# A change to a kernel

A Trainium2 kernel in raw Bass. Each change is traced through the code before it is run; then its result is given, and at the end why.

## The inputs

From the reference program:

~~~python
kernel_name = 'mk_hybrid_d2_jaxref_r8_0ae144'
~~~

The reference program's inputs, by name, type and shape:

~~~text
L0_attn_a_hidden_states: float32 [8, 256, 256]
L0_attn_a_Wq: float32 [2048, 256]
L0_attn_a_Wk: float32 [2048, 256]
L0_attn_a_Wv: float32 [2048, 256]
L0_attn_a_Wg: float32 [2048, 256]
L0_attn_a_Wo: float32 [256, 2048]
L0_attn_a_Ws1: float32 [16, 256]
L0_attn_a_Ws2: float32 [1024, 16]
L0_attn_a_bs2: float32 [1024]
L0_attn_a_g_norm_weight: float32 [128]
L0_attn_b_norm_w: float32 [256]
L0_attn_b_in_proj_w: float32 [3072, 256]
L0_attn_b_in_proj_b: float32 [3072]
L0_attn_b_conv_w: float32 [1536, 1, 4]
L0_attn_b_conv_b: float32 [1536]
L0_attn_b_x_proj_w: float32 [3096, 1536]
L0_attn_b_x_proj_b: float32 [3096]
L0_attn_b_A_log: float32 [24]
L0_attn_b_log2_alpha_base: float32 [24]
L0_attn_b_log2_beta: float32 [24]
L0_attn_b_surprise_ema: float32 [24]
L0_attn_b_out_proj_w: float32 [256, 1536]
L0_attn_b_out_proj_b: float32 [256]
L0_attn_b_res_gate: float32 [1]
L0_ffn_w_gate_up: float32 [2048, 256]
L0_ffn_w_proj: float32 [256, 1024]
L1_attn_a_qkv: float32 [256, 768]
L1_attn_a_o_proj: float32 [256, 256]
L1_attn_a_gamma: float32 [256]
L1_attn_a_beta: float32 [256]
L1_attn_b_w_q: float32 [256, 2048]
L1_attn_b_w_kv: float32 [256, 1024]
L1_attn_b_w_dense: float32 [2048, 256]
L1_ffn_gate_w: float32 [64, 256]
L1_ffn_w1: float32 [64, 176, 256]
L1_ffn_w2: float32 [64, 256, 176]
L1_ffn_w3: float32 [64, 176, 256]
L1_ffn_sw1: float32 [352, 256]
L1_ffn_sw2: float32 [256, 352]
L1_ffn_sw3: float32 [352, 256]
~~~

## The kernel

This version passes the check below. Parts that the changes do not touch are left out, as marked.

~~~python
from contextlib import ExitStack
import concourse.bass as bass
from concourse import mybir
F32 = mybir.dt.float32
BF16 = mybir.dt.bfloat16
F32R = mybir.dt.float32r
U32 = mybir.dt.uint32
I32 = mybir.dt.int32
ALU = mybir.AluOpType
ACT = mybir.ActivationFunctionType
AX = mybir.AxisListType
P = 128
BATCH, SEQ, D = 8, 256, 256
TILES = BATCH * SEQ // P
KD = D // P
TPB = SEQ // P
EPS_LN = 1e-5
EPS_F32 = 1.1920929e-07
def ds(i, n):
    return bass.ds(i, n)
class Steps:
    def __init__(self, engine, sem):
        self.engine, self.sem, self.base, self.n, self.first = engine, sem, 0, 0, 0
# ... lines 24 to 27 left out
    def wait(self, n):
        self.engine.wait_ge(self.sem, self.base + n)
# ... lines 30 to 43 left out
def pipelined(engine, rounds, step, per_round=None, steps=None):
# ... lines 45 to 58 left out
class Scope:
    def __init__(self, nc, layer):
        self.nc, self.layer, self.stack, self.sems = nc, layer, ExitStack(), []
# ... lines 62 to 68 left out
    def sb(self, name, shape, dt=F32):
        return self.stack.enter_context(self.nc.sbuf_tensor(f"{self.layer}_{name}", shape, dt))
    def ps(self, name, shape, dt=F32):
        return self.stack.enter_context(self.nc.psum_tensor(f"{self.layer}_{name}", shape, dt))
    def sem(self, name):
        self.sems.append(self.nc.alloc_semaphore(name=f"{self.layer}_{name}"))
        return self.sems[-1]
class SharedParts:
    def __init__(self, sync, gate_up, project, tanh, hidden, keep, store, all_stored, turns, gate, rounds, tiles, chunks):
# ... lines 78 to 85 stand in the diff
    def __init__(self, s):
        self.x = s.sb("x", [P, TILES, D])
        self.xT = s.sb("xT", [P, KD, TILES * P])
        self.ident = s.sb("ident", [P, P])
        self.upper = s.sb("upper", [P, P])
        self.ones = s.sb("ones", [P, P])
        self.minus_half = s.sb("minus_half", [P, TILES])
        self.ssm_norm_w, self.gamma, self.beta = (s.sb(n, [P, KD]) for n in ("ssm_norm_w", "gamma", "beta"))
def setup_block(nc, g, a, x_in, load=None):
    with Scope(nc, "setup") as s:
        loaded, made, own = s.sem("x_loaded"), s.sem("constants_made"), s.sem("pool_steps")
        with nc.Block() as block:
            @block.sync
            def _(sp):
                for h in range(4):
                    t = slice(h * TILES // 4, (h + 1) * TILES // 4)
# ... lines 102 to 119 left out
NT = TILES // 2
def norm_block(nc, g, layer, second=None, scale=None, bias=None, residual=False, keep=None, load=None, make=None, then=None, early=None):
    halves = range(2)
    ring, behind = 4, 3
    POOL_TILES = 6
    with Scope(nc, f"{layer}_norm") as s:
        stats = s.sb("stats", [P, TILES, 6])
        work = s.sb("work", [P, 9, TILES])
        xr = None if keep is not None else [s.sb(f"xr{i}", [P, D]) for i in range(ring)]
        ps = [s.ps(f"ps{i}", [P, KD, P]) for i in range(ring)] if then is None else then.turns
        stats_ready, dve_steps = s.sem("stats_ready"), s.sem("dve_steps")
        var_ready, rstd_ready, pool_steps = s.sem("var_ready"), s.sem("rstd_ready"), s.sem("pool_steps")
        xr_ready, turned, stored, kept_ready, added, added_late = (
            s.sem(n) for n in ("xr_ready", "turned", "stored", "kept_ready", "added", "added_late"))
        mean, ve, rstd, ratio, rstd2, both, shift = (work[:, i, :] for i in range(7))
        tmp, tmp2 = work[:, 7, :], work[:, 8, :]
        def normed(t):
            return keep[:, t, :] if keep is not None else xr[t % ring][:]
        with nc.Block() as block:
            @block.sync
# ... lines 140 to 146 stand in the diff
                st = Steps(dve, dve_steps)
                V = nc.vector
                def collect(h):
                    for t in range(h * NT, (h + 1) * NT):
                        V.bn_stats(stats[:, t, :], g.x[:, t, :]).then_inc(stats_ready, 1)
                def variance(h):
                    c = slice(h * NT, (h + 1) * NT)
                    dve.wait_ge(stats_ready, (h + 1) * NT)
                    st.mark(V.tensor_tensor(tmp[:, c], stats[:, c, 1], stats[:, c, 4], ALU.subtract))
# ... lines 156 to 165 left out
                def apply(h):
                    r = both if second is not None else rstd
                    dve.wait_ge(rstd_ready, h + 1)
                    for t in range(h * NT, (h + 1) * NT):
                        if keep is None:
                            wait(dve, turned, t - ring + 1)
                        V.tensor_scalar(normed(t), g.x[:, t, :], mean[:, t:t + 1], r[:, t:t + 1],
                                        ALU.subtract, ALU.mult).then_inc(xr_ready, 1)
# ... lines 174 to 179 left out
                if residual:
                    dve.wait_ge(kept_ready, 2)
                    for t in range(POOL_TILES, TILES):
                        dve.wait_ge(xr_ready, t + 1)
                        V.tensor_scalar(g.x[:, t, :], g.x[:, t, :], ratio[:, t:t + 1], shift[:, t:t + 1],
                                        ALU.mult, ALU.subtract).then_inc(added_late, 1)
                    dve.wait_ge(added_late, TILES - POOL_TILES)
# ... lines 187 to 189 left out
            def _(pool):
# ... lines 191 to 194 left out
                half = g.minus_half[:, 0:NT]
                def scales(h):
                    c = slice(h * NT, (h + 1) * NT)
                    pool.wait_ge(var_ready, h + 1)
                    if second is None:
                        G.tensor_tensor(rstd[:, c], ve[:, c], half, ALU.pow).then_inc(rstd_ready, 1)
# ... lines 201 to 209 left out
                if residual:
# ... lines 211 to 213 left out
                    for t in range(POOL_TILES):
                        pool.wait_ge(xr_ready, t + 1)
                        G.tensor_scalar(g.x[:, t, :], g.x[:, t, :], ratio[:, t:t + 1], shift[:, t:t + 1],
                                        ALU.mult, ALU.subtract).then_inc(added, 1)
                    pool.wait_ge(added, POOL_TILES)
                if then:
                    then.gpsimd(pool)
            @block.tensor
# ... lines 222 to 235 stand in the diff
                    then.tensor(pe)
            @block.scalar
            def _(act):
                if early:
                    early.scalar(act)
                for t in range(TILES):
# ... lines 242 to 249 stand in the diff
                                             scale=scale[:, k:k + 1],
                                             bias=0.0 if bias is None else bias[:, k:k + 1]).then_inc(stored, 1)
                act.wait_ge(stored, TILES * KD)
                if then:
                    then.scalar(act)
def wait(engine, sem, value):
    if not (isinstance(value, int) and value <= 0):
        engine.wait_ge(sem, value)
def carry(nc, g, carrier, value):
    scratch, carried = carrier
    wait(nc.gpsimd, carried, value)
    one = g.ones[:, 0:1]
    nc.gpsimd.tensor_tensor(scratch[:], one, one, ALU.add).then_inc(carried, 1)
HA, DA, MA = 16, 128, 64
PAIRS = HA // 2
# ... lines 265 to 293 left out
def prep_attn_a(nc, g, s, w, w_first, wo, ws1, s1, gw, tri, stri, small, big):
    ps = [s.ps(f"ps{i}", [P, 512]) for i in range(2)]
    masked, s1_ready, s1_kept, done = (s.sem(n) for n in ("masked", "s1_ready", "s1_kept", "scaled"))
    with nc.Block() as block:
        @block.gpsimd
        def _(pool):
            nc.gpsimd.memset(s1[:], 1.0).then_inc(masked, 1)
            for i in range(2):
                for j in range(3):
                    nc.gpsimd.tensor_copy(tri[:, i, j, :], (g.ones if j == 1 else g.upper)[:]).then_inc(masked, 1)
# ... lines 304 to 315 left out
        def _(pe):
            pe.wait_ge(small, 96)
            for c in range(4):
                if c >= 2:
                    pe.wait_ge(s1_kept, c - 1)
                for k in range(KD):
                    last = nc.tensor.matmul(ps[c % 2][0:16, :], ws1[:, k, :], g.xT[:, k, c * 512:(c + 1) * 512],
                                            start=(k == 0), stop=(k == KD - 1))
                last.then_inc(s1_ready, 1)
        @block.scalar
        def _(act):
            act.wait_ge(masked, 7)
            for c in range(4):
                act.wait_ge(s1_ready, c + 1)
                nc.scalar.activation(s1[0:16, c * 512:(c + 1) * 512], ps[c % 2][0:16, :], ACT.Copy).then_inc(s1_kept, 1)
            act.wait_ge(s1_kept, 4)
def attn_a_block(nc, g, a, s, w, wo, ws2, s1, cos, sin, tri, stri):
    two = range(2)
    def ring(name, n, shape, dt=F32):
        return [s.sb(f"{name}{i}", shape, dt) for i in range(n)]
    xh, xl = (s.sb(f"x_{n}", [P, KD, TOKENS], F32R) for n in ("high", "low"))
# ... lines 337 to 340 left out
    th = ring("th", 2, [P, 2, DA])
# ... lines 342 to 352 left out
    minus_half = g.minus_half[:, 0:2 * TPB].rearrange("p (u t) -> p u t", u=2)
# ... lines 354 to 357 left out
    S = s.ps("S", [P, TPB, P])
    Y = s.ps("Y", [P, 512])
    T = Y[:, 0:SEQ]
    (x_high, x_low, w_high, w_low) = (s.sem(n) for n in ("x_high", "x_low", "w_high", "w_low"))
    w_staged = [s.sem(f"w_staged{i}") for i in two]
    slots_out, q_out, k_out, vg_out, sc_out, ok_out, sums_out, esT_out, qvT_out, w2_out, o_out, ogT_out, y_out = (
        s.sem(n) for n in ("slots_out", "q_out", "k_out", "vg_out", "sc_out", "ok_out", "sums_out", "esT_out", "qvT_out",
                           "w2_out", "o_out", "ogT_out", "y_out"))
    clipped, q_roped, k_roped, gs_kept, sc_masked, nmax_ready, enz_ready, qv_ready, w2_masked, og_ready, y_added = (
        s.sem(n) for n in ("clipped", "q_roped", "k_roped", "gs_kept", "sc_masked", "nmax_ready", "enz_ready", "qv_ready",
                           "w2_masked", "og_ready", "y_added"))
    es_ready, vg_kept, esT_kept, ex_ready, qvT_kept, oss_ready, ogT_high, ogT_low, wo_high, wo_low = (
        s.sem(n) for n in ("es_ready", "vg_kept", "esT_kept", "ex_ready", "qvT_kept", "oss_ready", "ogT_high", "ogT_low", "wo_high", "wo_low"))
    on_ready, eps_set, osse_ready, rstd_ready, dve_steps = (s.sem(n) for n in ("on_ready", "eps_set", "osse_ready", "rstd_ready", "dve_steps"))
    rounds = BATCH * PAIRS
# ... lines 373 to 377 left out
    with nc.Block() as block:
        @block.sync
        def _(sp):
            for c in range((PAIRS - 1) * CHUNKS):
                wait(sp, w_low, c - 1)
                at_ = PAIR_W + c * P
                sp.dma_start(stage[c % 2][:], a["w_qkvg"][:, at_:at_ + P].rearrange("(k p) n -> p k n", p=P)).then_inc(w_staged[c % 2], 16)
        @block.tensor
        def _(pe):
# ... lines 387 to 389 left out
            def step(n, front, mid, late, last_):
# ... lines 391 to 399 left out
                def project(out, at_, done):
                    for c in two:
                        for k in range(KD):
                            for i, j in PARTS:
                                last = mm(out[:, c, :], w[j][:, pr % 2, k, at_ + c * P:at_ + (c + 1) * P],
                                          x[i][:, k, t0:t0 + SEQ], start=(k + i + j == 0), stop=(k == KD - 1 and j == 1))
                    last.then_inc(done, 1)
# ... lines 407 to 724 left out
        def _(pool):
            G = nc.gpsimd
            def split_w(c):
                pr, at_ = c // CHUNKS + 1, (c % CHUNKS) * P
                high, low = (w[i][:, pr % 2, :, at_:at_ + P] for i in two)
# ... lines 730 to 747 left out
H_FF = 4 * D
GROUP = 64
def ternary_block(nc, g, layer, w_gate_up, w_proj, guT, wpT):
# ... lines 751 to 759 left out
    two = range(2)
    with Scope(nc, layer) as s:
# ... lines 762 to 768 left out
        ps = [s.ps(f"ps{i}", [P, W]) for i in two]
        loaded = [s.sem(f"loaded{i}") for i in range(3)]
        cast, abs_ready, sign_ready, hat_ready, quantised, out_ready, turned, stored, steps = (s.sem(n) for n in (
# ... lines 772 to 776 left out
        with nc.Block() as block:
            @block.sync
            def _(sp):
                for r, (source, u, _) in enumerate(whole):
                    wait(sp, cast, r - 2)
                    sp.dma_start(w32[r % 3][:].rearrange("p (u n) -> p u n", u=u), source).then_inc(loaded[r % 3], 16)
            @block.scalar
            def _(act):
                F = nc.scalar.activation
                def keep(r):
                    _, u, to = whole[r]
                    act.wait_ge(turned, r + 1)
                    F(to, ps[r % 2][:].rearrange("p (u k n) -> p u k n", u=u, n=P), ACT.Copy).then_inc(stored, 1)
                def start(r):
# ... lines 791 to 793 left out
                    F(wb[i][:], w32[r % 3][:], ACT.Copy).then_inc(cast, 1)
# ... lines 795 to 799 left out
                for r in range(groups):
# ... lines 801 to 804 left out
                    F(w_out[r % 2][:], wq[r % 2][:], ACT.Copy).then_inc(out_ready, 1)
# ... lines 806 to 808 left out
                act.wait_ge(stored, groups)
            @block.vector
            def _(dve):
                st = Steps(dve, steps)
                V = nc.vector
                for r in range(groups):
# ... lines 815 to 825 left out
                    st.done(V.tensor_tensor(diff[i][:], hat[i][:], wb[i][:], ALU.subtract))
                    wait(dve, out_ready, r - 1)
                    V.tensor_tensor(wq[i][:], wb[i][:], diff[i][:], ALU.add).then_inc(quantised, 1)
            @block.tensor
            def _(pe):
                for r in range(groups):
                    pe.wait_ge(out_ready, r + 1)
                    wait(pe, stored, r - 1)
# ... lines 834 to 840 stand in the diff
    rounds = TOKENS // NT
# ... lines 842 to 992 stand in the diff
LN2 = 0.6931471805599453
HB = BATCH // 2
HT, HTILES = HB * SEQ, HB * TPB
def bcast(ap, n):
    return ap.rearrange("(a n) -> a n", a=1).to_broadcast([P, n])
def ssm_layer(nc, g, a):
    norm_block(nc, g, "ssm", second=EPS_F32, scale=g.ssm_norm_w, residual=True)
    for half in range(2):
        with Scope(nc, f"ssm{half}") as s:
            xm = [s.sb(f"x_inner_{n}", [P, CM, HT], F32R) for n in ("high", "low")]
            tab = HeadTable(s)
            weights = ScanWeights(a, s)
            with Scope(nc, f"ssm{half}_conv") as f:
                conv_block(nc, g, a, f, xm, half, tab, weights)
            scan_block(nc, g, a, s, xm, tab, half, weights)
class HeadTable:
    def __init__(self, s):
        self.dm = s.sb("dm", [P, HTILES, 2 * HM])
        self.values = s.sb("head_values", [P, 4, HM])
        self.coef = s.sb("coef", [P, HM])
        self.ab = s.sb("alpha_base", [P, 2, HM])
BOUNDS = (0, 5, 10, CM)
KG = len(BOUNDS) - 1
class ScanWeights:
    def __init__(self, a, s):
# ... lines 1018 to 1045 left out
def conv_block(nc, g, a, s, xm, half, tab, weights):
    two = range(2)
    PAD = 3
    NT = 512
    RW, RA = 3, 3
# ... lines 1051 to 1055 left out
    acc = [s.sb(f"acc{i}", [P, HB, SEQ]) for i in range(RA)]
    th = [s.sb(f"th{i}", [P, HB, SEQ]) for i in two]
    xg = [s.sb(f"xg{i}", [P, HB, SEQ]) for i in two]
    ps = [[s.ps(f"ps{i}{t}", [P, NT]) for t in two] for i in two]
# ... lines 1060 to 1073 left out
    with nc.Block() as block:
# ... lines 1075 to 1097 left out
        def _(pe):
            def project(c):
                pe.wait_ge(w_loaded[c % RW], 16 * (c // RW + 1))
                for t in two:
                    wait(pe, ps_kept, 2 * (c - 2) + t + 1)
                    at = half * HT + t * NT
                    for k in range(KD):
                        last = nc.tensor.matmul(ps[c % 2][t][:], w[c % RW][:, k, :], g.xT[:, k, at:at + NT],
                                                start=(k == 0), stop=(k == KD - 1))
                    last.then_inc(ps_out, 1)
# ... lines 1108 to 1165 left out
        def _(pool):
            for i in two:
                nc.gpsimd.memset(xp[i][:, :, 0:PAD], 0.0).then_inc(padded, 1)
            nc.gpsimd.memset(bt[:], 0.0).then_inc(zeroed, 1)
# ... lines 1170 to 1223 left out
    two = range(2)
# ... lines 1225 to 1239 left out
    BC, xt, gz = par("BC", [P, 2, SEQ]), par("xt", [P, TPB, P]), par("gz", [P, TPB, P])
    sq = par("sq", [P, 2, SEQ])
    t1, t2 = (sq[1][:, h, 0:HTILES * HM].rearrange("p (t n) -> p t n", n=HM) for h in two)
    zt, zth = s.sb("zt", [P, TPB, P]), s.sb("zth", [P, TPB, P])
    ssq, inv = s.sb("ssq", [P, 2, TPB, 2]), s.sb("inv", [P, 2, TPB, 2])
# ... lines 1245 to 1265 left out
    rounds = CM * HB
    def run(engine, step, per_round=None, steps=None):
# ... lines 1268 to 1580 left out
    def __init__(self, nc, g, s, wqkv, wo, w_scores, w_values, loaded):
        self.nc, self.g, self.wqkv, self.wo, self.loaded = nc, g, wqkv, wo, loaded
        self.out = (w_scores, w_values)
        self.wT = [s.sb(f"w_{n}_turned", [P, 2, D]) for n in "qkv"]
        self.T = [s.ps(f"T{i}", [P, 2, D]) for i in range(3)]
        self.W = s.ps("W", [P, 2, D])
        self.turned, self.turned_kept, self.product_out, self.product_kept = (s.sem(n) for n in (
            "turned", "turned_kept", "product_out", "product_kept"))
# ... lines 1589 to 1606 left out
    def scalar(self, act):
        F = self.nc.scalar.activation
        for i in range(3):
            act.wait_ge(self.turned, i + 1)
            F(self.wT[i][:], self.T[i][:], ACT.Copy).then_inc(self.turned_kept, 1)
        for n, scale in enumerate((D ** -0.5, 1.0)):
            act.wait_ge(self.product_out, n + 1)
            F(self.out[n][:], self.W[:], ACT.Copy, scale=scale).then_inc(self.product_kept, 1)
        act.wait_ge(self.product_kept, 2)
# ... lines 1616 to 1637 left out
    two = range(2)
# ... lines 1639 to 1649 left out
    (a_out, a_kept, v_out, v_kept, s_out, max_ready, exp_ready, exT_out, exT_kept, rs_ready, y_out, y_added) = (s.sem(n) for n in (
        "a_out", "a_kept", "v_out", "v_kept", "s_out", "max_ready", "exp_ready", "exT_out", "exT_kept", "rs_ready",
        "y_out", "y_added"))
# ... lines 1653 to 1759 left out
NE, TOPK, CAP, HE = 64, 6, 128, 176
HS = 2 * HE
TOKENS = BATCH * SEQ
SUMS = 2
def moe_layer(nc, g, a, layer, dram, out=None):
# ... lines 1765 to 1777 left out
    def __init__(self, nc, a, s):
        self.nc, self.a = nc, a
        self.w13 = [s.sb(f"w13_{i}", [P, KD, 2 * HE]) for i in range(WEIGHTS)]
        self.w2 = [s.sb(f"w2_{i}", [W2_ROWS, 2, D]) for i in range(WEIGHTS)]
        self.loaded = [s.sem(f"w_loaded{i}") for i in range(WEIGHTS)]
# ... lines 1783 to 1786 left out
def route_parts(nc, g, a, s, xn, xn_rows, x_rows, idx, weights):
    U = TILES // 2
    two = range(2)
# ... lines 1790 to 1805 left out
     found_ready, moved, merged_ready, merged_turned, idx_ready) = (s.sem(n) for n in (
         "loaded", "pads", "made", "scores_ready", "stored", "logits_out", "max_ready", "exp_ready", "mask_ready",
         "mask_turned", "val_ready", "found_ready", "moved", "merged_ready", "merged_turned", "idx_ready"))
    dve_steps = s.sem("dve_steps")
    shared = shared_expert(nc, g, a, s)
# ... lines 1811 to 1827 left out
    def gpsimd(pool):
        G = nc.gpsimd
        G.memset(zrow[:], 0.0).then_inc(made, 1)
        G.iota(order[:], pattern=[[-1, U * P]], base=TOKENS, channel_multiplier=0,
               allow_small_or_imprecise_dtypes=True).then_inc(made, 1)
        pool.wait_ge(made, 2)
        G.iota(slot[:], pattern=[[0, 1]], base=0, channel_multiplier=1,
               allow_small_or_imprecise_dtypes=True).then_inc(made, 1)
    def logits(pe, t):
# ... lines 1837 to 1857 left out
    def keep_logits(act, t):
# ... lines 1859 to 1866 left out
        mm, tr = nc.tensor.matmul, nc.tensor.transpose
# ... lines 1868 to 1884 left out
    def scalar(act):
        F = nc.scalar.activation
        keep_logits(act, TILES - 1)
        exps(act, 1)
        for j in range(shared.chunks):
            shared.tanh(act, 0, j)
        for c in range(shared.rounds):
            for u in range(shared.tiles):
                shared.keep(act, c, u)
                if u < shared.chunks and c + 1 < shared.rounds:
                    shared.tanh(act, c + 1, u)
    def vector(dve):
        st = Steps(dve, dve_steps)
        V = nc.vector
# ... lines 1899 to 1947 left out
        for r in two:
            half = slice(r * 512, (r + 1) * 512)
            V.tensor_tensor(val[0][:, half], R[r][:], order[:, half], ALU.mult).then_inc(val_ready, 1)
# ... lines 1951 to 1953 left out
        dve.wait_ge(found_ready, 1)
        dve.wait_ge(moved, 1)
        V.scalar_tensor_tensor(out=merged[:], in0=R[0][0:NE, 0:CAP][:, ::-1], scalar=float(U * P), in1=found[0:NE, :],
                               op0=ALU.subtract, op1=ALU.max).then_inc(merged_ready, 1)
        dve.wait_ge(merged_turned, 1)
        st.done(V.tensor_scalar(filler[:], R[1][:, 0:NE], 0.0, slot[:, 0:1], ALU.is_equal, ALU.mult))
# ... lines 1960 to 1966 stand in the diff
    CH, UT = len(parts), NT // P
    w13 = s.sb("sw13", [P, KD, 2 * HS])
    w2 = s.sb("sw2", [P, 3, D])
    hT = [s.sb(f"shared_hT{i}", [P, CH, NT]) for i in range(2)]
    th = [s.sb(f"shared_tanh{i}", [P, NT]) for i in range(2)]
    sg = [s.sb(f"shared_silu{i}", [P, NT]) for i in range(2)]
    gate = [s.ps(f"shared_gate{i}", [P, NT]) for i in range(2)]
    up = [s.ps(f"shared_up{i}", [P, NT]) for i in range(2)]
    y = [s.ps(f"shared_y{i}", [P, D]) for i in range(2)]
    loaded, silu_ready, gateup_ready, tanh_ready, h_ready, y_ready, y_kept = (s.sem(f"shared_{n}") for n in (
        "loaded", "silu_ready", "gateup_ready", "tanh_ready", "h_ready", "y_ready", "y_kept"))
    y_stored = [s.sem(f"shared_y_stored{i}") for i in range(2)]
    kept = [s.sb(f"shared_kept{i}", [P, UT, D]) for i in range(2)]
    rounds = TILES // UT
    turns = [bank[:, 0:D].rearrange("p (k n) -> p k n", n=P) for bank in y + up]
# ... lines 1982 to 1985 left out
    def gate_up(pe, c, j):
        at, size = parts[j]
        n = c * CH + j
        pe.wait_ge(loaded, 64)
        wait(pe, h_ready, n - 1)
        for bank, first in ((gate[n % 2], at), (up[n % 2], HS + at)):
            for k in range(KD):
                last = nc.tensor.matmul(bank[0:size, :], w13[:, k, first:first + size], g.xT[:, k, c * NT:(c + 1) * NT],
                                        start=(k == 0), stop=(k == KD - 1))
        last.then_inc(gateup_ready, 1)
    def project(pe, c, u):
        n = c * UT + u
        pe.wait_ge(h_ready, (c + 1) * CH)
        wait(pe, y_kept, n - 1)
        for j, (at, size) in enumerate(parts):
            last = nc.tensor.matmul(y[n % 2][:], hT[c % 2][0:size, j, u * P:(u + 1) * P], w2[0:size, j, :],
                                    start=(j == 0), stop=(j == CH - 1))
        last.then_inc(y_ready, 1)
    def tanh(act, c, j):
# ... lines 2005 to 2007 left out
        wait(act, silu_ready, n - 1)
        nc.scalar.activation(th[n % 2][0:size, :], gate[n % 2][0:size, :], ACT.Tanh, scale=0.5).then_inc(tanh_ready, 1)
    def hidden(dve, c, j):
        at, size = parts[j]
        n = c * CH + j
        dve.wait_ge(tanh_ready, n + 1)
        wait(dve, h_ready, n - 1)
        nc.vector.scalar_tensor_tensor(out=sg[n % 2][0:size, :], in0=th[n % 2][0:size, :], scalar=1.0,
                                       in1=gate[n % 2][0:size, :], op0=ALU.add, op1=ALU.mult).then_inc(silu_ready, 1)
        dve.wait_ge(silu_ready, n + 1)
        wait(dve, y_ready, (c - 1) * UT)
        nc.vector.tensor_tensor(hT[c % 2][0:size, j, :], sg[n % 2][0:size, :], up[n % 2][0:size, :], ALU.mult).then_inc(h_ready, 1)
    def keep(act, c, u):
# ... lines 2021 to 2023 left out
        nc.scalar.activation(kept[c % 2][:, u, :], y[n % 2][:], ACT.Copy, scale=0.5).then_inc(y_kept, 1)
    def store(sp, c, rows):
        sp.wait_ge(y_kept, (c + 1) * UT)
        sp.dma_start(rows[c * NT:(c + 1) * NT, :].rearrange("(t p) d -> p t d", p=P), kept[c % 2][:]).then_inc(y_stored[c % 2], 16)
# ... lines 2028 to 2030 left out
    return SharedParts(sync=sync, gate_up=gate_up, project=project, tanh=tanh, hidden=hidden, keep=keep, store=store,
                       all_stored=all_stored, turns=turns, gate=gate,
                       rounds=rounds, tiles=UT, chunks=CH)
def experts_block(nc, g, a, layer, xn_rows, idx, x_rows, weights):
    GATHERED, OUTS = 8, 4
    two = range(2)
    HH = HE // 2
    with Scope(nc, layer) as s:
        w13, w2, w_loaded = weights.w13, weights.w2, weights.loaded
        xe = [s.sb(f"xe{i}", [P, D + NE]) for i in range(GATHERED)]
        hh = [s.sb(f"hh{u}", [P, HE]) for u in two]
        xeT = [s.sb(f"xeT{u}", [P, KD, P]) for u in two]
        th = [s.sb(f"th{u}", [P, HE]) for u in two]
        sg = [s.sb(f"sg{u}", [P, HE]) for u in two]
# ... lines 2045 to 2051 left out
        stored = [s.sem(f"stored{i}") for i in range(OUTS)]
# ... lines 2053 to 2055 left out
        with nc.Block() as block:
            @block.sync
            def _(sp):
                for e in range(WEIGHTS, NE):
                    sp.wait_ge(y_out, e - WEIGHTS + 1)
                    weights.load(e)
                for i in range(OUTS):
                    sp.wait_ge(stored[i], 16 * (NE // OUTS))
# ... lines 2064 to 2085 left out
            def _(pe):
# ... lines 2087 to 2093 left out
                def gate_up(e):
                    pe.wait_ge(w_loaded[e % WEIGHTS], 32 * (e // WEIGHTS + 1))
                    pe.wait_ge(x_kept, e + 1)
                    wait(pe, hh_ready, e - 1)
                    for k in range(KD):
                        last = mm(H[e % 2][:], xeT[e % 2][:, k, :], w13[e % WEIGHTS][:, k, :], start=(k == 0), stop=(k == KD - 1))
                    last.then_inc(h_out, 1)
# ... lines 2101 to 2106 left out
                def project(e):
                    pe.wait_ge(w_kept, e + 1)
                    wait(pe, y_kept, e - 1)
                    for i in two:
                        last = mm(Yp[e % 2][:], hT[e % 2][:, i, :], w2[e % WEIGHTS][0:HH, i, :], start=(i == 0), stop=(i == 1))
                    last.then_inc(y_out, 1)
# ... lines 2113 to 2169 left out
def sum_block(nc, g, layer, x_rows, out=None):
    QT = TILES // 4
    with Scope(nc, layer) as s:
        part = [s.sb(f"part{i}", [P, TILES, D]) for i in range(SUMS - 1)]
        summed, stored = s.sem("summed"), s.sem("stored")
# ... lines 2175 to 2190 left out
            def _(dve):
                for q in range(4):
                    dve.wait_ge(loaded[q], 16 * SUMS)
                    for i in range(SUMS - 1):
                        wait(dve, summed, q * (SUMS - 1) + i if i else 0)
                        at = slice(q * QT, (q + 1) * QT)
                        nc.vector.tensor_tensor(g.x[:, at, :], g.x[:, at, :], part[i][:, at, :], ALU.add).then_inc(summed, 1)
HG, NG, DG = 16, 4, 128
# ... lines 2199 to 2222 left out
def gqa_block(nc, g, s, wq, wkv, wd, neg, idb, loaded, made):
    two, heads = range(2), range(HPG)
# ... lines 2225 to 2227 left out
    w_high, w_low, x_high, x_split = (s.sem(n) for n in ("w_high", "w_low", "x_high", "x_split"))
# ... lines 2229 to 2246 left out
    k_out, k_kept, v_out, v_kept, y_out, y_added = (s.sem(n) for n in (
        "k_out", "k_kept", "v_out", "v_kept", "y_out", "y_added"))
    dve_steps, act_steps = s.sem("dve_steps"), s.sem("act_steps")
    rounds = BATCH * NG
# ... lines 2251 to 2253 left out
    with nc.Block() as block:
# ... lines 2255 to 2426 left out
        def _(dve):
# ... lines 2428 to 2434 left out
            def round_(n, back, front):
# ... lines 2436 to 2453 left out
                def split_wd():
                    at = slice(n * HPG, (n + 1) * HPG)
                    dve.wait_ge(wd_high, n + 1)
                    V.tensor_tensor(wds[1][:, at], wd[:, at], wds[0][:, at], ALU.subtract).then_inc(wd_low, 1)
# ... lines 2458 to 2473 left out
                if n % NG == NG - 1:
                    b = n // NG
                    dve.wait_ge(y_out, b + 1)
                    xt = g.x[:, b * TPB:(b + 1) * TPB, :]
                    V.tensor_tensor(xt, xt, Y[:], ALU.add).then_inc(y_added, 1)
            run(round_)
            dve.wait_ge(y_added, BATCH)
        @block.gpsimd
        def _(pool):
            for b in range(BATCH):
                x, to = g.xT[:, :, b * SEQ:(b + 1) * SEQ], xc[b % 2]
                wait(pool, k_out, (b - 1) * NG)
                nc.gpsimd.tensor_copy(to[0][:], x).then_inc(x_high, 1)
                pool.wait_ge(x_high, b + 1)
                nc.gpsimd.tensor_tensor(to[1][:], x, to[0][:], ALU.subtract).then_inc(x_split, 1)
LAYERS = ("L0_attn_a", "L0_ffn", "L0_attn_b", "L0_ffn2", "L1_attn_a", "L1_ffn", "L1_attn_b", "L1_ffn2")
def build(nc, a, out, layers=LAYERS):
    with Scope(nc, "all") as s:
# ... lines 2492 to 2501 left out
        for layer in ("L0_ffn", "L0_attn_b", "L0_ffn2"):
            if layer not in layers:
                continue
            if layer == "L0_attn_b":
                ssm_layer(nc, g, a)
                continue
            with Scope(nc, f"{layer}_weights") as f:
                guT = f.sb("guT", [P, KD, 2 * H_FF], F32R)
                wpT = f.sb("wpT", [P, H_FF // P, D], F32R)
                moved = f.sem("weights_moved")
                again = layer == "L0_ffn2" and "L0_ffn" in layers
                def reload(pool):
                    for t, r in zip((guT, wpT), (gu_rows, wp_rows)):
                        pool.dma_start(t[:].rearrange("p a c -> p (a c)"), r).then_inc(moved, 16)
                def keep(pool):
                    for t, r in zip((guT, wpT), (gu_rows, wp_rows)):
# ... lines 2518 to 2525 stand in the diff
            moe_layer(nc, g, a, "moe1", (xn_rows, sums))
        if "L1_attn_b" in layers:
            gqa_layer(nc, g, a)
        if "L1_ffn2" in layers:
            moe_layer(nc, g, a, "moe2", (xn_rows, sums), out)
def lay_out(inputs):
# ... lines 2532 to 2591 left out
~~~

## The check

Each version is built for the chip and then run in the instruction-level simulator with its race detector on. The run must end, and the outputs must be finite and agree with the reference within bounds. A version can fail by a data race, a semaphore race, a deadlock, NaN or inf, wrong values, a read of memory that it has not written, or a refusal by the build. The simulator fills memory that was never written with NaN and refuses most reads of bytes that still belong to an earlier tile. The race detector takes semaphore waits and drains, with what follows from them, as order. Queue order serves between TensorE's matmuls and transposes, except in the row-tile case below; on another engine it does not order a compute instruction's write after an earlier compute instruction's read, whatever the distance. It also counts as data races, when nothing orders them, two engines on one PSUM bank and 32-partition quadrant, reads included; two matmuls from different row tiles of one tiling mode into one bank and quadrant; and two Pool instructions in which different Q7 cores both read or both write the same 16 partitions, the cores being counted from each operand's start partition. A wait on an engine's compute instruction covers its earlier compute instructions. Most reads of SBUF or PSUM bytes last written under another tensor's name are refused, padding included.

## Change 1, to the kernel above

~~~diff
--- before.py
+++ after.py
@@ -78,8 +78,9 @@
         self.sync, self.gate_up, self.project, self.tanh = sync, gate_up, project, tanh
         self.hidden, self.keep, self.store, self.all_stored = hidden, keep, store, all_stored
         self.turns, self.gate, self.rounds, self.tiles, self.chunks = turns, gate, rounds, tiles, chunks
-class RouteParts:
-    def __init__(self, turns, sync, gpsimd, logits, keep_logits, tensor, scalar, vector):
+class StageParts:
+    def __init__(self, turns, gpsimd, tensor, scalar, vector, sync=None, logits=None, keep_logits=None, quarter=None):
+        self.quarter = quarter
         self.turns, self.sync, self.gpsimd, self.logits, self.keep_logits = turns, sync, gpsimd, logits, keep_logits
         self.tensor, self.scalar, self.vector = tensor, scalar, vector
 class Shared:
@@ -140,7 +141,7 @@
             def _(sp):
                 if load:
                     load(sp)
-                if then:
+                if then and then.sync:
                     then.sync(sp)
             @block.vector
             def _(dve):
@@ -222,14 +223,15 @@
             def _(pe):
                 if early:
                     early.tensor(pe)
-                for t in range(TILES if then is None else TILES + behind + 2):
+                with_logits = then and then.logits
+                for t in range(TILES + behind + 2 if with_logits else TILES):
                     if t < TILES:
                         pe.wait_ge(xr_ready, t + 1)
                         wait(pe, stored, (t - ring + 1) * KD)
                         for k in range(KD):
                             last = nc.tensor.transpose(ps[t % ring][:, k, :], normed(t)[:, k * P:(k + 1) * P], g.ident[:])
                         last.then_inc(turned, 1)
-                    if then and t >= behind:
+                    if with_logits and t >= behind:
                         pe.wait_ge(stored, min(t - behind + 1, TILES) * KD)
                         then.logits(pe, t - behind)
                 if then:
@@ -242,8 +244,11 @@
                     act.wait_ge(turned, t + 1)
                     if scale is None:
                         nc.scalar.activation(g.xT[:, :, t * P:(t + 1) * P], ps[t % ring][:], ACT.Copy).then_inc(stored, KD)
-                        if then and t >= behind:
+                        if then and then.logits and t >= behind:
                             then.keep_logits(act, t - behind)
+                        if then and then.quarter and t % 4 == 3:
+                            act.wait_ge(stored, (t + 1) * KD)
+                            then.quarter(act, t // 4)
                         continue
                     for k in range(KD):
                         nc.scalar.activation(g.xT[:, k, t * P:(t + 1) * P], ps[t % ring][:, k, :], ACT.Identity,
@@ -834,7 +839,7 @@
                     for k in range(W // P):
                         last = nc.tensor.transpose(ps[r % 2][:, k * P:(k + 1) * P], w_out[r % 2][:, k * P:(k + 1) * P], g.ident[:])
                     last.then_inc(turned, 1)
-def ternary_ffn_block(nc, g, layer, guT, wpT, moved, again):
+def ternary_ffn_parts(nc, g, s, guT, wpT, moved, again):
     NT = 512
     CH = H_FF // P
     NU = NT // P
@@ -842,151 +847,148 @@
     STEPS = rounds * CH
     LATE = 2
     two = range(2)
-    with Scope(nc, layer) as s:
-        xh, xl = s.sb("x_high", [P, KD, TOKENS], F32R), s.sb("x_low", [P, KD, TOKENS], F32R)
-        hh = [s.sb(f"h_high{i}", [P, CH, NT], F32R) for i in two]
-        hl = [s.sb(f"h_low{i}", [P, CH, NT], F32R) for i in two]
-        th, sg = ([s.sb(f"{n}{i}", [P, NT]) for i in two] for n in ("tanh", "silu"))
-        h, sq = ([s.sb(f"{n}{i}", [P, NT]) for i in range(3)] for n in ("h", "h_square"))
-        acc = [s.sb(f"square_sum{i}", [P, NT]) for i in two]
-        ssum, inv = ([s.sb(f"{n}{i}", [P, NU]) for i in two] for n in ("ssum", "inv"))
-        gate = [s.ps(f"gate{i}", [P, NT]) for i in range(3)]
-        up = [s.ps(f"up{i}", [P, NT]) for i in two]
-        y = [s.ps(f"y{i}", [P, D]) for i in two]
-        ss = s.ps("ss", [P, NU])
-        (x_high, x_low, gate_out, up_out, tanh_ready, silu_ready, h_ready, high_ready, squared, low_ready, summed, ss_out,
-         ssum_ready, inv_ready, y_half, y_added) = (s.sem(n) for n in (
-             "x_high_ready", "x_low_ready", "gate_out", "up_out", "tanh_ready", "silu_ready", "h_ready", "high_ready", "squared",
-             "low_ready", "summed", "ss_out", "ssum_ready", "inv_ready", "y_half", "y_added"))
-        def halves_before(n):
-            return 2 * NU * n
-        def sums_to(b):
-            return b // CH * (CH - 1) + b % CH
-        with nc.Block() as block:
-            @block.tensor
-            def _(pe):
-                mm = nc.tensor.matmul
-                def gate_up(i):
-                    m, j = i // CH, i % CH
-                    if j == 0:
-                        pe.wait_ge(x_low, m + 1)
-                    wait(pe, silu_ready, i - 2)
-                    for k in range(KD):
-                        for part in (xh, xl):
-                            last = mm(gate[i % 3][:], guT[:, k, j * P:(j + 1) * P], part[:, k, m * NT:(m + 1) * NT],
-                                      start=(k == 0 and part is xh), stop=(k == KD - 1 and part is xl))
-                    last.then_inc(gate_out, 1)
-                    wait(pe, h_ready, i - 1)
-                    for k in range(KD):
-                        for part in (xh, xl):
-                            last = mm(up[i % 2][:], guT[:, k, H_FF + j * P:H_FF + (j + 1) * P], part[:, k, m * NT:(m + 1) * NT],
-                                      start=(k == 0 and part is xh), stop=(k == KD - 1 and part is xl))
-                    last.then_inc(up_out, 1)
-                def sum_squares(n):
-                    pe.wait_ge(summed, (n + 1) * (CH - 1))
-                    wait(pe, ssum_ready, n)
-                    for u in range(NU):
-                        last = mm(ss[:, u:u + 1], acc[n % 2][:, u * P:(u + 1) * P], g.ones[:, 0:1], start=True, stop=True)
-                    last.then_inc(ss_out, 1)
-                def project(i):
-                    n, u, half = i // CH, (i % CH) // 2, i % 2
-                    if i % CH == 0:
-                        pe.wait_ge(low_ready, (n + 1) * CH)
-                    if half == 0:
-                        wait(pe, y_added, n * NU + u - 1)
-                    for j in range(half * CH // 2, (half + 1) * CH // 2):
-                        for part in (hh[n % 2], hl[n % 2]):
-                            last = mm(y[u % 2][:], part[:, j, u * P:(u + 1) * P], wpT[:, j, :],
-                                      start=(j == 0 and part is hh[n % 2]), stop=(j == CH - 1 and part is hl[n % 2]))
-                    last.then_inc(y_half, 1)
-                if again:
-                    pe.wait_ge(moved, 32)
-                for i in range(STEPS + CH + LATE):
-                    if i < STEPS:
-                        gate_up(i)
-                    b = i - CH - LATE
-                    if b >= 0:
-                        project(b)
-                        if b % CH == 0:
-                            sum_squares(b // CH)
-            @block.scalar
-            def _(act):
-                F = nc.scalar.activation
-                for c in range(rounds):
-                    F(xh[:, :, c * NT:(c + 1) * NT], g.xT[:, :, c * NT:(c + 1) * NT], ACT.Copy).then_inc(x_high, 1)
-                for i in range(STEPS + 1):
-                    if i < STEPS:
-                        act.wait_ge(gate_out, i + 1)
-                        wait(act, silu_ready, i - 1)
-                        F(th[i % 2][:], gate[i % 3][:], ACT.Tanh, scale=0.5).then_inc(tanh_ready, 1)
-                    b = i - 1
-                    if b >= 0:
-                        m, j = b // CH, b % CH
-                        act.wait_ge(h_ready, b + 1)
-                        wait(act, y_half, halves_before(m - 2) + 2 * NU - (1 if j < CH // 2 else 0))
-                        F(hh[m % 2][:, j, :], h[b % 3][:], ACT.Copy).then_inc(high_ready, 1)
-                        if b >= 3:
-                            wait(act, summed, sums_to(b - 3 if (b - 3) % CH else b - 2))
-                        F(sq[b % 3][:], h[b % 3][:], ACT.Square).then_inc(squared, 1)
-            @block.gpsimd
-            def _(pool):
-                for n in range(rounds):
-                    pool.wait_ge(ssum_ready, n + 1)
-                    wait(pool, y_added, (n - 1) * NU)
-                    nc.gpsimd.tensor_tensor(inv[n % 2][:], ssum[n % 2][:], g.minus_half[:, 0:NU], ALU.pow).then_inc(inv_ready, 1)
-                pool.wait_ge(moved, 32)
-            @block.vector
-            def _(dve):
-                V = nc.vector
-                def low(b):
-                    m, j = b // CH, b % CH
-                    dve.wait_ge(high_ready, b + 1)
-                    wait(dve, y_half, halves_before(m - 2) + 2 * NU - (1 if j < CH // 2 else 0))
-                    V.tensor_tensor(hl[m % 2][:, j, :], h[b % 3][:], hh[m % 2][:, j, :], ALU.subtract).then_inc(low_ready, 1)
-                def add_square(b):
-                    m, j = b // CH, b % CH
-                    if j == 0:
-                        return
-                    dve.wait_ge(squared, b + 1)
-                    wait(dve, summed, m * (CH - 1) + j - 1)
-                    if j == 1:
-                        wait(dve, ss_out, m - 1)
-                    V.tensor_tensor(acc[m % 2][:], sq[(b - 1) % 3][:] if j == 1 else acc[m % 2][:], sq[b % 3][:],
-                                    ALU.add).then_inc(summed, 1)
-                for c in range(rounds):
-                    dve.wait_ge(x_high, c + 1)
-                    V.tensor_tensor(xl[:, :, c * NT:(c + 1) * NT], g.xT[:, :, c * NT:(c + 1) * NT],
-                                    xh[:, :, c * NT:(c + 1) * NT], ALU.subtract).then_inc(x_low, 1)
-                for i in range(STEPS + CH + LATE):
-                    b = i - CH - LATE
-                    if i < STEPS:
-                        dve.wait_ge(tanh_ready, i + 1)
-                        wait(dve, h_ready, i - 1)
-                        V.scalar_tensor_tensor(out=sg[i % 2][:], in0=th[i % 2][:], scalar=1.0, in1=gate[i % 3][:],
-                                               op0=ALU.add, op1=ALU.mult).then_inc(silu_ready, 1)
-                    if 1 <= i <= STEPS:
-                        low(i - 1)
-                    if i < STEPS:
-                        dve.wait_ge(up_out, i + 1)
-                        dve.wait_ge(silu_ready, i + 1)
-                        wait(dve, squared, i - 2)
-                        wait(dve, low_ready, i - 2)
-                        V.tensor_tensor(h[i % 3][:], sg[i % 2][:], up[i % 2][:], ALU.mult).then_inc(h_ready, 1)
-                    if 1 <= i <= STEPS:
-                        add_square(i - 1)
-                    if b >= 0 and b % CH == 0:
-                        n = b // CH
-                        dve.wait_ge(ss_out, n + 1)
-                        wait(dve, inv_ready, n - 1)
-                        V.tensor_scalar(ssum[n % 2][:], ss[:], 1.0 / H_FF, 4 * EPS_F32, ALU.mult, ALU.add).then_inc(ssum_ready, 1)
-                    if b >= 0 and b % 2 == 1:
-                        n, u = b // CH, b % CH // 2
-                        xt = g.x[:, n * NU + u, :]
-                        dve.wait_ge(inv_ready, n + 1)
-                        dve.wait_ge(y_half, b + 1)
-                        V.scalar_tensor_tensor(out=xt, in0=y[u % 2][:], scalar=inv[n % 2][:, u:u + 1],
-                                               in1=xt, op0=ALU.mult, op1=ALU.add).then_inc(y_added, 1)
-                dve.wait_ge(y_added, TILES)
+    xh, xl = s.sb("x_high", [P, KD, TOKENS], F32R), s.sb("x_low", [P, KD, TOKENS], F32R)
+    hh = [s.sb(f"h_high{i}", [P, CH, NT], F32R) for i in two]
+    hl = [s.sb(f"h_low{i}", [P, CH, NT], F32R) for i in two]
+    th, sg = ([s.sb(f"{n}{i}", [P, NT]) for i in two] for n in ("tanh", "silu"))
+    h, sq = ([s.sb(f"{n}{i}", [P, NT]) for i in range(3)] for n in ("h", "h_square"))
+    acc = [s.sb(f"square_sum{i}", [P, NT]) for i in two]
+    ssum, inv = ([s.sb(f"{n}{i}", [P, NU]) for i in two] for n in ("ssum", "inv"))
+    gate = [s.ps(f"gate{i}", [P, NT]) for i in range(3)]
+    up = [s.ps(f"up{i}", [P, NT]) for i in two]
+    y = [s.ps(f"y{i}", [P, D]) for i in two]
+    ss_bank = s.ps("ss", [P, D])
+    ss = ss_bank[:, 0:NU]
+    (x_high, x_low, gate_out, up_out, tanh_ready, silu_ready, h_ready, high_ready, squared, low_ready, summed, ss_out,
+     ssum_ready, inv_ready, y_half, y_added) = (s.sem(n) for n in (
+         "x_high_ready", "x_low_ready", "gate_out", "up_out", "tanh_ready", "silu_ready", "h_ready", "high_ready", "squared",
+         "low_ready", "summed", "ss_out", "ssum_ready", "inv_ready", "y_half", "y_added"))
+    def halves_before(n):
+        return 2 * NU * n
+    def sums_to(b):
+        return b // CH * (CH - 1) + b % CH
+    turns = [bank[:, 0:D].rearrange("p (k n) -> p k n", n=P) for bank in (y[0], y[1], ss_bank, gate[2])]
+    def tensor(pe):
+        mm = nc.tensor.matmul
+        def gate_up(i):
+            m, j = i // CH, i % CH
+            if j == 0:
+                pe.wait_ge(x_low, m + 1)
+            wait(pe, silu_ready, i - 2)
+            for k in range(KD):
+                for part in (xh, xl):
+                    last = mm(gate[i % 3][:], guT[:, k, j * P:(j + 1) * P], part[:, k, m * NT:(m + 1) * NT],
+                              start=(k == 0 and part is xh), stop=(k == KD - 1 and part is xl))
+            last.then_inc(gate_out, 1)
+            wait(pe, h_ready, i - 1)
+            for k in range(KD):
+                for part in (xh, xl):
+                    last = mm(up[i % 2][:], guT[:, k, H_FF + j * P:H_FF + (j + 1) * P], part[:, k, m * NT:(m + 1) * NT],
+                              start=(k == 0 and part is xh), stop=(k == KD - 1 and part is xl))
+            last.then_inc(up_out, 1)
+        def sum_squares(n):
+            pe.wait_ge(summed, (n + 1) * (CH - 1))
+            wait(pe, ssum_ready, n)
+            for u in range(NU):
+                last = mm(ss[:, u:u + 1], acc[n % 2][:, u * P:(u + 1) * P], g.ones[:, 0:1], start=True, stop=True)
+            last.then_inc(ss_out, 1)
+        def project(i):
+            n, u, half = i // CH, (i % CH) // 2, i % 2
+            if i % CH == 0:
+                pe.wait_ge(low_ready, (n + 1) * CH)
+            if half == 0:
+                wait(pe, y_added, n * NU + u - 1)
+            for j in range(half * CH // 2, (half + 1) * CH // 2):
+                for part in (hh[n % 2], hl[n % 2]):
+                    last = mm(y[u % 2][:], part[:, j, u * P:(u + 1) * P], wpT[:, j, :],
+                              start=(j == 0 and part is hh[n % 2]), stop=(j == CH - 1 and part is hl[n % 2]))
+            last.then_inc(y_half, 1)
+        if again:
+            pe.wait_ge(moved, 32)
+        for i in range(STEPS + CH + LATE):
+            if i < STEPS:
+                gate_up(i)
+            b = i - CH - LATE
+            if b >= 0:
+                project(b)
+                if b % CH == 0:
+                    sum_squares(b // CH)
+    def quarter(act, c):
+        nc.scalar.activation(xh[:, :, c * NT:(c + 1) * NT], g.xT[:, :, c * NT:(c + 1) * NT], ACT.Copy).then_inc(x_high, 1)
+    def scalar(act):
+        F = nc.scalar.activation
+        for i in range(STEPS + 1):
+            if i < STEPS:
+                act.wait_ge(gate_out, i + 1)
+                wait(act, silu_ready, i - 1)
+                F(th[i % 2][:], gate[i % 3][:], ACT.Tanh, scale=0.5).then_inc(tanh_ready, 1)
+            b = i - 1
+            if b >= 0:
+                m, j = b // CH, b % CH
+                act.wait_ge(h_ready, b + 1)
+                wait(act, y_half, halves_before(m - 2) + 2 * NU - (1 if j < CH // 2 else 0))
+                F(hh[m % 2][:, j, :], h[b % 3][:], ACT.Copy).then_inc(high_ready, 1)
+                if b >= 3:
+                    wait(act, summed, sums_to(b - 3 if (b - 3) % CH else b - 2))
+                F(sq[b % 3][:], h[b % 3][:], ACT.Square).then_inc(squared, 1)
+    def gpsimd(pool):
+        for n in range(rounds):
+            pool.wait_ge(ssum_ready, n + 1)
+            wait(pool, y_added, (n - 1) * NU)
+            nc.gpsimd.tensor_tensor(inv[n % 2][:], ssum[n % 2][:], g.minus_half[:, 0:NU], ALU.pow).then_inc(inv_ready, 1)
+        pool.wait_ge(moved, 32)
+    def vector(dve):
+        V = nc.vector
+        def low(b):
+            m, j = b // CH, b % CH
+            dve.wait_ge(high_ready, b + 1)
+            wait(dve, y_half, halves_before(m - 2) + 2 * NU - (1 if j < CH // 2 else 0))
+            V.tensor_tensor(hl[m % 2][:, j, :], h[b % 3][:], hh[m % 2][:, j, :], ALU.subtract).then_inc(low_ready, 1)
+        def add_square(b):
+            m, j = b // CH, b % CH
+            if j == 0:
+                return
+            dve.wait_ge(squared, b + 1)
+            wait(dve, summed, m * (CH - 1) + j - 1)
+            if j == 1:
+                wait(dve, ss_out, m - 1)
+            V.tensor_tensor(acc[m % 2][:], sq[(b - 1) % 3][:] if j == 1 else acc[m % 2][:], sq[b % 3][:],
+                            ALU.add).then_inc(summed, 1)
+        for c in range(rounds):
+            dve.wait_ge(x_high, c + 1)
+            V.tensor_tensor(xl[:, :, c * NT:(c + 1) * NT], g.xT[:, :, c * NT:(c + 1) * NT],
+                            xh[:, :, c * NT:(c + 1) * NT], ALU.subtract).then_inc(x_low, 1)
+        for i in range(STEPS + CH + LATE):
+            b = i - CH - LATE
+            if i < STEPS:
+                dve.wait_ge(tanh_ready, i + 1)
+                wait(dve, h_ready, i - 1)
+                V.scalar_tensor_tensor(out=sg[i % 2][:], in0=th[i % 2][:], scalar=1.0, in1=gate[i % 3][:],
+                                       op0=ALU.add, op1=ALU.mult).then_inc(silu_ready, 1)
+            if 1 <= i <= STEPS:
+                low(i - 1)
+            if i < STEPS:
+                dve.wait_ge(up_out, i + 1)
+                dve.wait_ge(silu_ready, i + 1)
+                wait(dve, squared, i - 2)
+                wait(dve, low_ready, i - 2)
+                V.tensor_tensor(h[i % 3][:], sg[i % 2][:], up[i % 2][:], ALU.mult).then_inc(h_ready, 1)
+            if 1 <= i <= STEPS:
+                add_square(i - 1)
+            if b >= 0 and b % CH == 0:
+                n = b // CH
+                dve.wait_ge(ss_out, n + 1)
+                wait(dve, inv_ready, n - 1)
+                V.tensor_scalar(ssum[n % 2][:], ss[:], 1.0 / H_FF, 4 * EPS_F32, ALU.mult, ALU.add).then_inc(ssum_ready, 1)
+            if b >= 0 and b % 2 == 1:
+                n, u = b // CH, b % CH // 2
+                xt = g.x[:, n * NU + u, :]
+                dve.wait_ge(inv_ready, n + 1)
+                dve.wait_ge(y_half, b + 1)
+                V.scalar_tensor_tensor(out=xt, in0=y[u % 2][:], scalar=inv[n % 2][:, u:u + 1],
+                                       in1=xt, op0=ALU.mult, op1=ALU.add).then_inc(y_added, 1)
+        dve.wait_ge(y_added, TILES)
+    return StageParts(turns=turns, gpsimd=gpsimd, tensor=tensor, scalar=scalar, vector=vector, quarter=quarter)
 HM, DM, SM = 24, 64, 64
 DI = HM * DM
 CM = DI // P
@@ -1960,7 +1962,7 @@
         V.scalar_tensor_tensor(out=idx[:], in0=filler[:], scalar=float(TOKENS), in1=R[1][:, 0:NE],
                                op0=ALU.add, op1=ALU.subtract).then_inc(idx_ready, 1)
         dve.wait_ge(idx_ready, 1)
-    return RouteParts(turns=shared.turns, sync=sync, gpsimd=gpsimd, logits=logits, keep_logits=keep_logits, tensor=tensor, scalar=scalar, vector=vector)
+    return StageParts(turns=shared.turns, sync=sync, gpsimd=gpsimd, logits=logits, keep_logits=keep_logits, tensor=tensor, scalar=scalar, vector=vector)
 def shared_expert(nc, g, a, s):
     NT = 512
     parts = [(c * P, min(P, HS - c * P)) for c in range(3)]
@@ -2518,8 +2520,9 @@
                         pool.dma_start(r, t[:].rearrange("p a c -> p (a c)")).then_inc(moved, 16)
                 if not again:
                     ternary_block(nc, g, f"{layer}_quant", a["L0_ffn_w_gate_up"], a["L0_ffn_w_proj"], guT, wpT)
-                norm_block(nc, g, layer, make=reload if again else keep)
-                ternary_ffn_block(nc, g, layer, guT, wpT, moved, again)
+                with Scope(nc, layer) as q:
+                    ffn = ternary_ffn_parts(nc, g, q, guT, wpT, moved, again)
+                    norm_block(nc, g, layer, make=reload if again else keep, then=ffn)
         if "L1_attn_a" in layers:
             small_attn_layer(nc, g, a)
         if "L1_ffn" in layers:
~~~

### Trace

1. The diff in order.
 - `RouteParts` becomes `StageParts`, with optional `sync`, `logits`, `keep_logits` and `quarter`.
 - norm sync: `then.sync` is called only if it is set.
 - norm tensor: the loop runs `TILES + behind + 2` trips only with `logits`.
 - norm scalar: after every fourth tile, `wait_ge(stored, (t + 1) * KD)` and then `then.quarter(act, t // 4)`.
 - `ternary_ffn_block` becomes `ternary_ffn_parts`. Its buffers move to a caller's scope. `ss` becomes a slice of `ss_bank` [P, D]. `turns` is y[0], y[1], ss_bank, gate[2]. The x_high copies move into `quarter`. The private Block is gone.
 - The route return is renamed.
 - `build`: one Scope holds both parts, and the norm runs with `then=ffn`.

2. Space. Per partition, ffn takes xh+xl 32 KiB, hh 32, hl 32, th+sg 8, h+sq 12 and acc 4, so 120 KiB plus a few small tiles. The weights guT and wpT take 16 + 8 KiB, and the printed g tensors about 34 KiB. The norm adds xr 4 KiB, stats 384 B and work 576 B. The sum is about 183 KiB, well below the roughly 208 KiB usable. PSUM holds gate 3, up 2, y 2 and ss 1, which is eight banks if each tensor has its own. The norm allocates none when `then` is set. Closed.

3. Shapes of the turns. `bank[:, 0:D].rearrange("p (k n) -> p k n", n=P)` gives [P, 2, P], and D = 256 fits y, ss_bank and the first half of gate[2]. `ps[t % ring]` with ring 4 uses all four: t = 0, 4, 8, 12 use y[0]; t = 1, 5, 9, 13 use y[1]; t = 2, 6, 10, 14 use ss_bank; t = 3, 7, 11, 15 use gate[2]. Scalar and vector engines may read PSUM. Legal.

4. Does the new order deadlock? DVE collects and applies 16 tiles, with `keep` None, so `wait(dve, turned, t - ring + 1)`: t = 15 needs turned 12. PE transposes t = 15 after xr_ready 16 and stored (15 - 3) * 2 = 24. ACT keeps tile t after turned t + 1; at t = 3 it waits stored 8, its own increments, and issues quarter 0. None of these waits on ffn work. The call to `then.vector(dve)` lies in the left-out lines 187 to 189; `StageParts` supplies `vector`, and with that call DVE reaches `wait_ge(x_high, 1)`. ACT gives x_high up to 4. No cycle appears.

5. Is xT in order for `quarter` and for the low part? ACT writes xT for tiles 0 to 3, waits stored 8, then reads columns 0:512, incrementing x_high. DVE waits x_high c + 1 before reading the same columns and xh. At c = 3 stored is 32 before the copy. PE reads xh and xl for m after `wait_ge(x_low, m + 1)`. Closed by that wait.

6. g.x is now updated in the same Block as the norm. DVE reads g.x in `apply`, and later `y_added` writes it. Same-engine order does not serve for a write after a read. The write waits `y_half` b + 1; the project matmul that gives it follows PE's `wait_ge(xr_ready, 16)`, so every apply has completed. `collect`'s reads precede those increments too, on the same engine. Closed by `y_half`.

7. The turn banks on handover. The old Block boundary between norm and ffn is gone, so each turn bank needs an explicit wait between ACT's last read of it and PE's first ffn write.
 - y[0] and y[1]: the last reads are t = 12 and t = 13. The first write is `project(0)` at i = 10, after `wait_ge(low_ready, 8)`. low_ready follows high_ready, which ACT issues in `scalar`, after `act.wait_ge(stored, TILES * KD)`. Closed for both.
 - ss_bank: last read at t = 14. `sum_squares(0)` waits summed 7, which needs `squared` from ACT's `scalar`. Closed.
 - gate[2]: last read at t = 15, `activation(g.xT[..., 15 * P:16 * P], ps[3][:], ACT.Copy)`. The first ffn write is `gate_up(2)`, where i % 3 = 2. This one needs a trace.

8. PE from its last transpose:
 - t = 15: waits xr_ready 16 and stored 24 (tiles 0 to 11 kept), writes gate[2] columns 0:256 and increments turned to 16.
 - In the `again` case also `wait_ge(moved, 32)`, a DMA count that says nothing of ACT.
 - `gate_up(0)`: `wait_ge(x_low, 1)`; `wait(pe, silu_ready, -2)` is dropped; it writes gate[0]; h_ready -1 is dropped; it writes up[0].
 - `gate_up(1)`: j = 1, so no x_low wait; silu_ready -1 is dropped; it writes gate[1]; h_ready 0 is dropped by `value <= 0`; it writes up[1].
 - `gate_up(2)`: j = 2, no x_low wait; `wait(pe, silu_ready, 0)` is dropped; it writes gate[2][:] with start at k = 0. The wait on h_ready 1 comes only after these matmuls.

 So, apart from `moved` in the `again` case, the only ffn wait in front of the write is x_low >= 1.

9. Does x_low >= 1 carry tile 15's keep? x_low 1 comes from DVE's c = 0 subtraction, after `wait_ge(x_high, 1)`. x_high 1 is ACT's quarter 0, issued at t = 3 after stored 8. ACT's keep for t = 15 comes twelve tiles later in its queue. DVE's c = 0 also follows `apply(1)`, whose last wait is turned 12, a PE count. Neither includes the read at t = 15, nor x_high 4. The strongest fact PE has about ACT is stored 24, that is, t = 11, the previous user of the same bank. The transpose of t = 15 is ordered before gate_up(2) on the TensorE queue, yet ACT's read of it is not.

10. Could PE's time in gate_up(0) and gate_up(1) serve as order? They are 16 matmuls with no wait among them on ACT. The detector takes waits and drains, not elapsed time. The Trainium skill's PSUM page calls for semaphore guarding by bank and quadrant, and says the hardware does not arbitrate between TensorE writing and ScalarE reading one bank. Here both touch gate[2]'s bank in all four quadrants, and the matmul also overwrites the very 256 columns being read.

11. The formula that used to suffice: `silu_ready` i - 2 protects gate[i % 3] against the silu read of i - 3, and for i = 2 there was no earlier reader inside the block. With gate[2] lent as a turn there is one, t = 15. The first block's barrier used to cover the phase change; nothing printed replaces it for this bank.

12. Remaining places. The pool waits `ssum_ready` before `inv`, whose buffer is fresh. `moved` is still waited at 32 at the end. MoE callers pass `sync` and `logits`, with no `quarter`, so their paths are unchanged.

13. Weighing: space, shapes, counts and xT order close. The unordered pair is ACT's read of gate[2] at t = 15 against PE's matmul in gate_up(2). It is present on every schedule as a missing order and is met in the first ffn layer, before any wrong value would be compared. The forecast is a data race on that PSUM bank.

Verdict before the run: it fails with a data race (chance of passing: 4 in 100).

### Result

The version failed with a data race.

~~~text
PsumBankConflict: PSUM bank conflict (core 0): Activation READ(L0_ffn_gate2) and the earlier PE WRITE(L0_ffn_gate2) both use PSUM bank 2, partitions 0-31, and nothing orders them: the earlier instruction is PE instruction #5579 and engine Activation is only synchronized with PE instructions through #5560.
Prior Instruction I-15128 :  PE Matmult out=[dt.float32@L0_ffn_gate2_set:[[512, 128], [1, 512]]] in=[dt.float32r@L0_ffn_x_high_set+2048:[[4096, 128], [1, 512]], dt.float32r@L0_ffn_weights_guT_set+2304:[[4096, 128], [1, 128]]] start_tensor_calc=False stop_tensor_calc=False tile_size=(128, 128) tile_position=(0, 0) 
Current Instruction I-15764 : ACT Activation out=[dt.float32@all_xT_set+1920:[[4096, 128], [2048, 2], [1, 128]]] in=[dt.float32@L0_ffn_gate2_set:[[512, 128], [1, 256]], 0, 1, 0] func=ActivationFunctionType.Copy  update:S[L0_ffn_norm_stored]+=2
~~~

## Trying a fix

Steps 8 and 9 found this fault: PE #5579 is gate_up(2)'s third matmul into L0_ffn_gate2, bank 2, and the Activation read is tile 15's keep, synchronized through #5560 only. PE needs x_high 4 before that write, because quarter 3 follows stored 32; gate_up(0) and gate_up(1) stay early.

~~~diff
--- before.py
+++ after.py
@@ -875,4 +875,6 @@
             if j == 0:
                 pe.wait_ge(x_low, m + 1)
+            if i == 2:
+                pe.wait_ge(x_high, rounds)
             wait(pe, silu_ready, i - 2)
             for k in range(KD):
~~~

The wait on x_high 4 puts tile 15's read before gate_up(2), since ACT waits stored 32 before quarter 3. It cannot deadlock: quarter 3 needs only turned 16, which PE gives before entering tensor. The count is exact, four quarters of one increment each. The other lent banks already have later waits from ACT. A fault in a left-out line or a second hidden one remains the risk, a modest one. Chance of passing: 88 in 100.

The patched version passed the check.

The run confirms that the patch cures the race and that no further fault stood behind it in the check; the patched version was not run on a chip. `gate_up(0)` and `gate_up(1)` keep their early start. Given up is `gate_up(2)` ahead of quarter 3's copy, slightly more than tile 15's read requires. A wait for `stored` at `TILES * KD` before `then.tensor(pe)` would serve too, but would hold the first two back as well.

## Why change 1 failed

A bank lent to the norm may be written by the ffn only after a wait that carries ACT's last read of it; the order of PE's own queue does not carry that read. In the passing kernel the norm and the ffn ran in separate Blocks, and the norm had its own PSUM tensors. A chip would be exposed too; whether the two accesses overlap in a given run is not known.

The trace in hindsight. The forecast was right, and by the right cause. Steps 8 and 9 decided it, and they hold. Step 10's 16 matmuls agree with the distance of 19 between the message's two PE numbers.

Step 4, and the places of DVE's phases in steps 6 and 9, rest on the left-out lines around `then.vector`, which step 4 says. The patched version does not test the closures of y[0], y[1] and `ss_bank` in step 7 by themselves, since its added wait for `x_high` 4 stands before their first ffn writes too; they rest on the printed waits. The trace named no second fault, and the run showed none.

To carry over. When two Blocks are merged and one phase borrows the other's PSUM banks, find for each lent bank the last reader in the old phase and the first writer in the new one. Then check that a wait in front of that write carries that very read, with `wait` calls at value 0 or below counted as absent.
